# A change to a kernel

A Trainium2 kernel in Tile for eight cores. Each change is traced through the code before it is run; then its result is given, and at the end why.

## The inputs

From the reference program:

~~~python
kernel_name = 'mk_xattn_ffn_d1_seqx_r4_90878f'
~~~

The reference program's inputs, by name, type and shape, before any split over the cores:

~~~text
x: bfloat16 [32, 112, 256]
ctx_768: bfloat16 [32, 375, 192]
L0_xattn_Wq: bfloat16 [256, 1024]
L0_xattn_Wkv: bfloat16 [192, 2048]
L0_xattn_Wproj: bfloat16 [1024, 256]
L0_xattn_bproj: bfloat16 [256]
L0_ffn_gate_w: bfloat16 [256, 8]
L0_ffn_gate_up_w: bfloat16 [8, 256, 1024]
L0_ffn_down_w: bfloat16 [8, 512, 256]
~~~

## The kernel

This version passes the check below.

~~~python
import concourse.bass as bass
import concourse.tile as tile
from concourse import mybir
from concourse.masks import make_identity
F32 = mybir.dt.float32
BF = mybir.dt.bfloat16
ALU = mybir.AluOpType
ACT = mybir.ActivationFunctionType
AX = mybir.AxisListType
PSUM = bass.MemoryType.PSUM
EPS = 1e-5
def input_shard_spec():
    ax = ("core_a", "core_b", "hbm")
    return {"x": (ax, None, None), "ctx_768": (ax, None, None)}
def kernel(tc, ins, outs):
    nc = tc.nc
    x, y = ins["x"], ins["ctx_768"]
    wq, wkv, wpr, bpr = (ins["L0_xattn_" + k] for k in ("Wq", "Wkv", "Wproj", "bproj"))
    wg, wgu, wd = (ins["L0_ffn_" + k] for k in ("gate_w", "gate_up_w", "down_w"))
    out = outs[0]
    NB, Q, D = 4, 112, 256
    T = NB * Q
    with (
        tc.sbuf_pool(name="const", bufs=1) as const,
        tc.sbuf_pool(name="small", bufs=4) as small,
    ):
      with (
        tc.sbuf_pool(name="attn", bufs=1) as attn,
        tc.sbuf_pool(name="work", bufs=3) as work,
        tc.sbuf_pool(name="pp", bufs=18) as pp,
      ):
        x_sb = attn.tile([Q, NB, D], BF, name="x_sb")
        y_sb = attn.tile([125, NB, 576], BF, name="y_sb")
        yr = y[:, :, :].rearrange("b (p j) c -> p b (j c)", j=3)
        xr = x[:, :, :].rearrange("b q d -> q b d")
        wk_sb = attn.tile([128, 3, 1024], BF, name="wk_sb")
        wv_sb = attn.tile([128, 3, 1024], BF, name="wv_sb")
        wkr = wkv[:, 0:1024].rearrange("(s p) n -> p s n", p=64)
        wvr = wkv[:, 1024:2048].rearrange("(s p) n -> p s n", p=64)
        wq_sb = attn.tile([128, 2, 1024], BF, name="wq_sb")
        wpr_sb = attn.tile([128, 8, D], BF, name="wpr_sb")
        bpr_sb = attn.tile([Q, D], BF, name="bpr_sb")
        wg_sb = const.tile([128, 2, 8], BF, name="wg_sb")
        nc.sync.dma_start(out=y_sb[:, 0:2], in_=yr[:, 0:2])
        nc.scalar.dma_start(out=x_sb[:], in_=xr)
        nc.sync.dma_start(out=wk_sb[:64], in_=wkr)
        nc.scalar.dma_start(out=wk_sb[64:], in_=wkr)
        nc.sync.dma_start(out=wq_sb[:], in_=wq[:, :].rearrange("(k p) n -> p k n", p=128))
        nc.sync.dma_start(out=y_sb[:, 2:4], in_=yr[:, 2:4])
        nc.sync.dma_start(out=wv_sb[:64], in_=wvr)
        nc.sync.dma_start(out=wv_sb[64:], in_=wvr)
        nc.sync.dma_start(out=bpr_sb[:], in_=bpr[:].unsqueeze(0).broadcast_to([Q, D]))
        nc.sync.dma_start(out=wpr_sb[:], in_=wpr[:, :].rearrange("(k p) n -> p k n", p=128))
        nc.sync.dma_start(out=wg_sb[:], in_=wg[:, :].rearrange("(k p) n -> p k n", p=128))
        wgu_sb, wd_sb = [], []
        for e in range(8):
            a = const.tile([128, 2, 1024], BF, name=f"wgu{e}")
            b = const.tile([128, 4, D], BF, name=f"wd{e}")
            nc.sync.dma_start(out=a[:], in_=wgu[e].rearrange("(k p) n -> p k n", p=128))
            nc.sync.dma_start(out=b[:], in_=wd[e].rearrange("(k p) n -> p k n", p=128))
            wgu_sb.append(a)
            wd_sb.append(b)
        ident = const.tile([128, 128], BF, name="ident")
        make_identity(nc, ident[:])
        mhalf = const.tile([Q, 1], F32, name="mhalf")
        nc.gpsimd.memset(mhalf[:], -0.5)
        V, A = nc.vector.tensor_copy, nc.scalar.copy
        def layernorm(src, dst):
            st = small.tile([Q, 6], F32, name="st")
            nc.vector.bn_stats(out=st[:], in_=src)
            mv = small.tile([Q, 2], F32, name="mv")
            nc.vector.bn_aggr(out=mv[:], in_=st[:])
            rs = small.tile([Q, 1], F32, name="rs")
            nc.gpsimd.tensor_scalar_add(mv[:, 1:2], mv[:, 1:2], EPS)
            nc.gpsimd.tensor_tensor(rs[:], mv[:, 1:2], mhalf[:], ALU.pow)
            nc.vector.tensor_scalar(dst, src, mv[:, 0:1], rs[:], ALU.subtract, ALU.mult)
        yT = attn.tile([128, 2, 3, 375], BF, name="yT")
        xb = const.tile([Q, NB, D], F32, name="xb")
        xT = attn.tile([128, 2, T], BF, name="xT")
        qT = attn.tile([128, 8, T], BF, name="qT")
        kT = [attn.tile([128, 8, 2, 384], BF, name=f"kT{p}") for p in range(2)]
        vv = [attn.tile([125, 2, 3, 16, 65], BF, name=f"vv{p}") for p in range(2)]
        x1 = const.tile([Q, NB, D], F32, name="x1")
        x1T = const.tile([128, 2, T], BF, name="x1T")
        wts = const.tile([Q, NB, 8], F32, name="wts")
        for p in range(2):
            nc.gpsimd.memset(kT[p][:, :, :, 375:384], 0.0)
            nc.gpsimd.memset(vv[p][:, :, :, :, 64:65], 1.0)
        with (
            tc.tile_pool(name="pair", bufs=3, space=PSUM) as pair,
            tc.tile_pool(name="at", bufs=2, space=PSUM) as at,
            tc.manual_schedule(engines={mybir.EngineType.PE}),
        ):
            def ty(p):
                for s in range(3):
                    ps = at.tile([128, 3, 128], BF, name="ps_at")
                    for j in range(3):
                        for i in range(2):
                            nc.tensor.transpose(ps[64 * i : 64 * i + 64, j, :125], y_sb[:, 2 * p + i, j * 192 + s * 64 : j * 192 + s * 64 + 64], ident[:125, :125])
                    V(yT[:, p, s, :].rearrange("p (j n) -> p j n", j=3), ps[:, :, :125])
            def k_unit(p, c):
                ps = pair.tile([128, 2, 512], F32, name="ps_pair")
                for s in range(3):
                    for i in range(2):
                        r = slice(64 * i, 64 * i + 64)
                        nc.tensor.matmul(ps[:, i, :375], lhsT=wk_sb[r, s, c * 128 : c * 128 + 128], rhs=yT[r, p, s, :], start=s == 0, stop=s == 2)
                A(kT[p][:, c, 0, :375], ps[:, 0, :375])
                V(kT[p][:, c, 1, :375], ps[:, 1, :375])
            def v_unit(p, j, hf):
                ps = pair.tile([128, 2, 512], F32, name="ps_pair")
                for s in range(3):
                    for i in range(2):
                        r = slice(64 * i, 64 * i + 64)
                        nc.tensor.matmul(ps[:125, i, :], lhsT=yT[r, p, s, j * 125 : j * 125 + 125], rhs=wv_sb[r, s, hf * 512 : hf * 512 + 512], start=s == 0, stop=s == 2)
                for i, f in ((0, A), (1, V)):
                    f(vv[p][:, i, j, hf * 8 : hf * 8 + 8, :64], ps[:125, i, :].rearrange("p (h d) -> p h d", d=64))
            def s_unit(b, c):
                s = pair.tile([128, 2, 512], F32, name="ps_pair")
                for j in range(3):
                    for i in range(2):
                        r = slice(64 * i, 64 * i + 64)
                        nc.tensor.matmul(s[:, i, j * Q : j * Q + Q], lhsT=kT[b // 2][r, c, b % 2, j * 125 : j * 125 + 128], rhs=qT[r, c, b * Q : b * Q + Q], start=True, stop=True)
                p = pp.tile([125, 2, 336], BF, name="p")
                nc.scalar.activation(p[:], s[:125, :, :336], ACT.Exp, scale=0.125)
                return p[:].rearrange("p i n -> p (i n)")
            def pv_unit(b, g, ps2, o_sb):
                ob = at.tile([128, 4, 65], F32, name="ps_at")
                for cc in range(2):
                    for i in range(2):
                        h = 4 * g + 2 * cc + i
                        for j in range(3):
                            o0 = i * 336 + j * Q
                            m = min(128, 672 - o0)
                            nc.tensor.matmul(ob[:m, 2 * cc + i, :], lhsT=ps2[cc][:, o0 : o0 + m], rhs=vv[b // 2][:, b % 2, j, h, :], start=j == 0, stop=j == 2)
                rl = small.tile([Q, 4, 1], F32, name="rl")
                nc.vector.reciprocal(rl[:], ob[:Q, :, 64:65])
                nc.vector.tensor_tensor(o_sb[:, 4 * g : 4 * g + 4, :], ob[:Q, :, :64], rl[:].broadcast_to([Q, 4, 64]), ALU.mult)
            def post1(b, o_sb):
                of = o_sb[:].rearrange("q h d -> q (h d)")
                oT = work.tile([128, 8, Q], BF, name="oT")
                ps = at.tile([128, 8, Q], BF, name="ps_at")
                for c in range(8):
                    nc.tensor.transpose(ps[:, c, :], of[:, c * 128 : c * 128 + 128], ident[:Q, :Q])
                V(oT[:], ps[:])
                pr = at.tile([128, D], F32, name="ps_at")
                for c in range(8):
                    nc.tensor.matmul(pr[:Q], lhsT=oT[:, c, :], rhs=wpr_sb[:, c, :], start=c == 0, stop=c == 7)
                nc.vector.tensor_tensor(x1[:, b, :], pr[:Q], xb[:, b, :], ALU.add)
                xn = work.tile([Q, D], BF, name="xn")
                layernorm(x1[:, b, :], xn[:])
                return xn
            def post2(b, xn):
                ps = at.tile([128, 2, Q], BF, name="ps_at")
                for k in range(2):
                    nc.tensor.transpose(ps[:, k, :], xn[:, k * 128 : k * 128 + 128], ident[:Q, :Q])
                V(x1T[:, :, b * Q : b * Q + Q], ps[:])
                lg = at.tile([128, 8], F32, name="ps_at")
                for k in range(2):
                    nc.tensor.matmul(lg[:Q], lhsT=x1T[:, k, b * Q : b * Q + Q], rhs=wg_sb[:, k, :], start=k == 0, stop=k == 1)
                ls = small.tile([Q, 8], F32, name="ls")
                V(ls[:], lg[:Q])
                m8 = small.tile([Q, 8], F32, name="m8")
                nc.vector.max(m8[:], ls[:])
                d12 = small.tile([Q, 1], F32, name="d12")
                nc.vector.tensor_tensor(d12[:], m8[:, 0:1], m8[:, 1:2], ALU.subtract)
                th = small.tile([Q, 1], F32, name="th")
                nc.scalar.activation(th[:], d12[:], ACT.Tanh, scale=0.5)
                w1 = small.tile([Q, 1], F32, name="w1")
                nc.vector.tensor_scalar(w1[:], th[:], 0.5, 0.5, ALU.mult, ALU.add)
                w2 = small.tile([Q, 1], F32, name="w2")
                nc.vector.tensor_scalar(w2[:], th[:], -0.5, 0.5, ALU.mult, ALU.add)
                t1 = small.tile([Q, 8], F32, name="t1")
                nc.vector.tensor_scalar(t1[:], ls[:], m8[:, 0:1], w1[:], ALU.is_equal, ALU.mult)
                t2 = small.tile([Q, 8], F32, name="t2")
                nc.vector.tensor_scalar(t2[:], ls[:], m8[:, 1:2], w2[:], ALU.is_equal, ALU.mult)
                nc.vector.tensor_tensor(wts[:, b, :], t1[:], t2[:], ALU.add)
            ty(0)
            for b in range(NB):
                xn = work.tile([Q, D], BF, name="xn")
                layernorm(x_sb[:, b, :], xn[:])
                ps = at.tile([128, 2, Q], BF, name="ps_at")
                for k in range(2):
                    nc.tensor.transpose(ps[:, k, :], xn[:, k * 128 : k * 128 + 128], ident[:Q, :Q])
                V(xT[:, :, b * Q : b * Q + Q], ps[:])
                nc.gpsimd.tensor_tensor(xb[:, b, :], x_sb[:, b, :], bpr_sb[:], ALU.add)
            for c in range(8):
                k_unit(0, c)
            for c in range(0, 8, 2):
                ps = pair.tile([128, 2, 512], F32, name="ps_pair")
                for i in range(2):
                    for k in range(2):
                        nc.tensor.matmul(ps[:, i, :T], lhsT=wq_sb[:, k, (c + i) * 128 : (c + i) * 128 + 128], rhs=xT[:, k, :], start=k == 0, stop=k == 1)
                (A if c % 4 else V)(qT[:, c : c + 2, :], ps[:, :, :T])
            ty(1)
            P = {}
            osb, xns = {}, {}
            k1 = [lambda c=c: k_unit(1, c) for c in range(8)]
            v0 = [lambda j=j, hf=hf: v_unit(0, j, hf) for hf in range(2) for j in range(3)]
            v1 = [lambda j=j, hf=hf: v_unit(1, j, hf) for hf in range(2) for j in range(3)]
            def pv(b, g):
                if g == 0:
                    osb[b] = work.tile([Q, 16, 64], BF, name="o_sb")
                pv_unit(b, g, [P[b, 2 * g], P[b, 2 * g + 1]], osb[b])
            def p1(b):
                xns[b] = post1(b, osb[b])
            def p2(b):
                post2(b, xns[b])
            def phase(b, units, early):
                n = len(units)
                done = 0
                for c in range(8):
                    P[b, c] = s_unit(b, c)
                    while done < min(n, ((c + 1) * n + 7) // 8):
                        units[done]()
                        done += 1
                    for f in early.get(c, []):
                        f()
            phase(0, v0 + k1[:3], {})
            L = lambda f, *a: lambda: f(*a)
            phase(1, k1[3:], {1: [L(pv, 0, 0)], 3: [L(pv, 0, 1)], 5: [L(pv, 0, 2)], 7: [L(pv, 0, 3)]})
            phase(2, v1[:3], {1: [L(pv, 1, 0), L(p1, 0)], 3: [L(pv, 1, 1)], 5: [L(pv, 1, 2), L(p2, 0)], 7: [L(pv, 1, 3)]})
            phase(3, v1[3:], {1: [L(pv, 2, 0), L(p1, 1)], 3: [L(pv, 2, 1)], 5: [L(pv, 2, 2), L(p2, 1)], 7: [L(pv, 2, 3)]})
            pv(3, 0)
            p1(2)
            pv(3, 1)
            pv(3, 2)
            p2(2)
            pv(3, 3)
            p1(3)
            p2(3)
      with tc.sbuf_pool(name="late", bufs=1) as late, tc.sbuf_pool(name="work2", bufs=3, reuse_waits="tile") as work:
        res = late.tile([Q, NB, D], BF, name="res")
        with tc.tile_pool(name="mm", bufs=8, space=PSUM) as mm:
            for e in range(8):
                h = work.tile([128, 4, T], BF, name="h")
                for f in range(4):
                    g = mm.tile([128, T], F32, name="ps_mm")
                    u = mm.tile([128, T], F32, name="ps_mm")
                    for k in range(2):
                        nc.tensor.matmul(g[:], lhsT=wgu_sb[e][:, k, f * 128 : f * 128 + 128], rhs=x1T[:, k, :], start=k == 0, stop=k == 1)
                    for k in range(2):
                        nc.tensor.matmul(u[:], lhsT=wgu_sb[e][:, k, 512 + f * 128 : 640 + f * 128], rhs=x1T[:, k, :], start=k == 0, stop=k == 1)
                    sg = work.tile([128, T], BF, name="sg")
                    nc.scalar.activation(sg[:], g[:], ACT.Silu)
                    nc.vector.tensor_tensor(h[:, f, :], u[:], sg[:], ALU.mult)
                for b in range(NB):
                    yp = mm.tile([128, D], F32, name="ps_mm")
                    for f in range(4):
                        nc.tensor.matmul(yp[:Q], lhsT=h[:, f, b * Q : b * Q + Q], rhs=wd_sb[e][:, f, :], start=f == 0, stop=f == 3)
                    dst = x1[:, b, :] if e < 7 else res[:, b, :]
                    nc.vector.scalar_tensor_tensor(dst, yp[:Q], wts[:, b, e : e + 1], x1[:, b, :], ALU.mult, ALU.add)
        every = late.tile([Q, 8, NB, D], BF, name="every")
        with tc.collective(replica_groups=[list(range(8))], shared_outs=[every[:]], sems=1) as cc:
            (recv,) = cc.sems
            cc.remote_dma_broadcast_einops(every[:], res[:], remote_sem=recv, repeat="R p b f -> S p R b f")
            cc.wait_inc(recv, 16, acquire=[every[:]])
        nc.sync.dma_start(out=out[:, :, :].rearrange("(r b) q d -> q r b d", r=8), in_=every[:])
~~~

## The check

Each version is built for the chip and then run in the instruction-level simulator with its race detector on. The run must end, and the outputs must be finite and agree with the reference within bounds. A version can fail by a data race, a semaphore race, a deadlock, NaN or inf, wrong values, a read of memory that it has not written, or a refusal by the build. The simulator fills memory that was never written with NaN and refuses most reads of bytes that still belong to an earlier tile. Tile gives a tile its slot at its first write; tiles of one tag take their slots in the order in which the code first writes them, while other ready work may be reordered; a deadlock over slots is found when the kernel is built. The race detector takes semaphore waits and drains, with what follows from them, as order. Queue order serves between TensorE's matmuls and transposes, except in the row-tile case below; on another engine it does not order a compute instruction's write after an earlier compute instruction's read, whatever the distance. It also counts as data races, when nothing orders them, two engines on one PSUM bank and 32-partition quadrant, reads included; two matmuls from different row tiles of one tiling mode into one bank and quadrant; and two Pool instructions in which different Q7 cores both read or both write the same 16 partitions, the cores being counted from each operand's start partition. A wait on an engine's compute instruction covers its earlier compute instructions. Most reads of SBUF or PSUM bytes last written under another tensor's name are refused, padding included.

## Change 1, to the kernel above

~~~diff
--- before.py
+++ after.py
@@ -1,7 +1,8 @@
 import concourse.bass as bass
 import concourse.tile as tile
 from concourse import mybir
-from concourse.masks import make_identity
+from concourse.dve_ops import TENSOR_MUL_SAT
+from concourse.masks import make_identity, make_upper_triangular
 F32 = mybir.dt.float32
 BF = mybir.dt.bfloat16
 ALU = mybir.AluOpType
@@ -9,6 +10,12 @@
 AX = mybir.AxisListType
 PSUM = bass.MemoryType.PSUM
 EPS = 1e-5
+ET = mybir.EngineType
+I32 = mybir.dt.int32
+F16 = mybir.dt.float16
+U32 = mybir.dt.uint32
+CAP = 224
+BIG = 3.0e38
 def input_shard_spec():
     ax = ("core_a", "core_b", "hbm")
     return {"x": (ax, None, None), "ctx_768": (ax, None, None)}
@@ -27,7 +34,8 @@
       with (
         tc.sbuf_pool(name="attn", bufs=1) as attn,
         tc.sbuf_pool(name="work", bufs=3) as work,
-        tc.sbuf_pool(name="pp", bufs=18) as pp,
+        tc.sbuf_pool(name="pp", bufs=17) as pp,
+        tc.sbuf_pool(name="late", bufs=1) as late,
       ):
         x_sb = attn.tile([Q, NB, D], BF, name="x_sb")
         y_sb = attn.tile([125, NB, 576], BF, name="y_sb")
@@ -42,13 +50,15 @@
         bpr_sb = attn.tile([Q, D], BF, name="bpr_sb")
         wg_sb = const.tile([128, 2, 8], BF, name="wg_sb")
         nc.sync.dma_start(out=y_sb[:, 0:2], in_=yr[:, 0:2])
+        nc.scalar.dma_start(out=wk_sb[:64, :, :512], in_=wkr[:, :, :512])
+        nc.sync.dma_start(out=wk_sb[64:, :, :512], in_=wkr[:, :, :512])
         nc.scalar.dma_start(out=x_sb[:], in_=xr)
-        nc.sync.dma_start(out=wk_sb[:64], in_=wkr)
-        nc.scalar.dma_start(out=wk_sb[64:], in_=wkr)
-        nc.sync.dma_start(out=wq_sb[:], in_=wq[:, :].rearrange("(k p) n -> p k n", p=128))
-        nc.sync.dma_start(out=y_sb[:, 2:4], in_=yr[:, 2:4])
+        nc.sync.dma_start(out=wk_sb[:64, :, 512:], in_=wkr[:, :, 512:])
+        nc.sync.dma_start(out=wk_sb[64:, :, 512:], in_=wkr[:, :, 512:])
+        nc.scalar.dma_start(out=wq_sb[:], in_=wq[:, :].rearrange("(k p) n -> p k n", p=128))
         nc.sync.dma_start(out=wv_sb[:64], in_=wvr)
         nc.sync.dma_start(out=wv_sb[64:], in_=wvr)
+        nc.sync.dma_start(out=y_sb[:, 2:4], in_=yr[:, 2:4])
         nc.sync.dma_start(out=bpr_sb[:], in_=bpr[:].unsqueeze(0).broadcast_to([Q, D]))
         nc.sync.dma_start(out=wpr_sb[:], in_=wpr[:, :].rearrange("(k p) n -> p k n", p=128))
         nc.sync.dma_start(out=wg_sb[:], in_=wg[:, :].rearrange("(k p) n -> p k n", p=128))
@@ -64,6 +74,16 @@
         make_identity(nc, ident[:])
         mhalf = const.tile([Q, 1], F32, name="mhalf")
         nc.gpsimd.memset(mhalf[:], -0.5)
+        tri = const.tile([Q, Q], BF, name="tri")
+        make_upper_triangular(nc, tri[:], 1.0, diag=False)
+        ones = const.tile([Q, Q], BF, name="ones")
+        nc.gpsimd.memset(ones[:], 1.0)
+        iof = const.tile([Q, 448], F32, name="iof")
+        nc.gpsimd.iota(iof[:], pattern=[[1, 448]], base=0, channel_multiplier=0, allow_small_or_imprecise_dtypes=True)
+        io448 = const.tile([Q, 448], F16, name="io448")
+        nc.gpsimd.tensor_copy(io448[:], iof[:])
+        io1 = const.tile([Q, CAP], BF, name="io1")
+        nc.gpsimd.tensor_scalar_add(io1[:], iof[:, :CAP], 1.0)
         V, A = nc.vector.tensor_copy, nc.scalar.copy
         def layernorm(src, dst):
             st = small.tile([Q, 6], F32, name="st")
@@ -81,8 +101,13 @@
         kT = [attn.tile([128, 8, 2, 384], BF, name=f"kT{p}") for p in range(2)]
         vv = [attn.tile([125, 2, 3, 16, 65], BF, name=f"vv{p}") for p in range(2)]
         x1 = const.tile([Q, NB, D], F32, name="x1")
-        x1T = const.tile([128, 2, T], BF, name="x1T")
-        wts = const.tile([Q, NB, 8], F32, name="wts")
+        xnk = const.tile([128, NB, D], BF, name="xnk")
+        nc.gpsimd.memset(xnk[96:128], 0.0)
+        pd = const.tile([128, 2, 8, CAP], BF, name="pd")
+        nc.gpsimd.memset(pd[96:128], 0.0)
+        sc = const.tile([Q, NB, 16], BF, name="sc")
+        oh = const.tile([Q, NB, 2, 8], F32, name="oh")
+        w12 = const.tile([Q, NB, 2], F32, name="w12")
         for p in range(2):
             nc.gpsimd.memset(kT[p][:, :, :, 375:384], 0.0)
             nc.gpsimd.memset(vv[p][:, :, :, :, 64:65], 1.0)
@@ -135,45 +160,178 @@
                 rl = small.tile([Q, 4, 1], F32, name="rl")
                 nc.vector.reciprocal(rl[:], ob[:Q, :, 64:65])
                 nc.vector.tensor_tensor(o_sb[:, 4 * g : 4 * g + 4, :], ob[:Q, :, :64], rl[:].broadcast_to([Q, 4, 64]), ALU.mult)
-            def post1(b, o_sb):
-                of = o_sb[:].rearrange("q h d -> q (h d)")
-                oT = work.tile([128, 8, Q], BF, name="oT")
+            def post_t(b):
+                of = osb[b][:].rearrange("q h d -> q (h d)")
+                oT[b] = work.tile([128, 8, Q], BF, name="oT")
                 ps = at.tile([128, 8, Q], BF, name="ps_at")
                 for c in range(8):
                     nc.tensor.transpose(ps[:, c, :], of[:, c * 128 : c * 128 + 128], ident[:Q, :Q])
-                V(oT[:], ps[:])
+                A(oT[b][:], ps[:])
+            def post_p(b):
                 pr = at.tile([128, D], F32, name="ps_at")
                 for c in range(8):
-                    nc.tensor.matmul(pr[:Q], lhsT=oT[:, c, :], rhs=wpr_sb[:, c, :], start=c == 0, stop=c == 7)
+                    nc.tensor.matmul(pr[:Q], lhsT=oT[b][:, c, :], rhs=wpr_sb[:, c, :], start=c == 0, stop=c == 7)
                 nc.vector.tensor_tensor(x1[:, b, :], pr[:Q], xb[:, b, :], ALU.add)
-                xn = work.tile([Q, D], BF, name="xn")
-                layernorm(x1[:, b, :], xn[:])
-                return xn
-            def post2(b, xn):
+                layernorm(x1[:, b, :], xnk[:Q, b, :])
+            def post_x(b):
                 ps = at.tile([128, 2, Q], BF, name="ps_at")
                 for k in range(2):
-                    nc.tensor.transpose(ps[:, k, :], xn[:, k * 128 : k * 128 + 128], ident[:Q, :Q])
-                V(x1T[:, :, b * Q : b * Q + Q], ps[:])
+                    nc.tensor.transpose(ps[:, k, :], xnk[:Q, b, k * 128 : k * 128 + 128], ident[:Q, :Q])
+                xt2[b] = work.tile([128, 2, Q], BF, name="xt2")
+                V(xt2[b][:], ps[:])
+            def post_r(b):
                 lg = at.tile([128, 8], F32, name="ps_at")
                 for k in range(2):
-                    nc.tensor.matmul(lg[:Q], lhsT=x1T[:, k, b * Q : b * Q + Q], rhs=wg_sb[:, k, :], start=k == 0, stop=k == 1)
+                    nc.tensor.matmul(lg[:Q], lhsT=xt2[b][:, k, :], rhs=wg_sb[:, k, :], start=k == 0, stop=k == 1)
                 ls = small.tile([Q, 8], F32, name="ls")
                 V(ls[:], lg[:Q])
                 m8 = small.tile([Q, 8], F32, name="m8")
                 nc.vector.max(m8[:], ls[:])
+                ix = small.tile([Q, 8], U32, name="ix")
+                nc.vector.max_index(ix[:], m8[:], ls[:])
+                ixf = small.tile([Q, 2], F32, name="ixf")
+                V(ixf[:], ix[:, 0:2])
+                i8 = iof[:, 0:8]
+                gt = small.tile([Q, 8], F32, name="gt")
+                for k in range(2):
+                    nc.vector.tensor_scalar(oh[:, b, k, :], i8, ixf[:, k : k + 1], None, ALU.is_equal)
+                nc.vector.tensor_scalar(gt[:], i8, ixf[:, 0:1], None, ALU.is_gt)
+                nc.vector.tensor_tensor(sc[:, b, 0:8], oh[:, b, 0, :], oh[:, b, 1, :], ALU.add)
+                nc.vector.scalar_tensor_tensor(sc[:, b, 8:16], i8, ixf[:, 1:2], gt[:], ALU.is_gt, ALU.add)
                 d12 = small.tile([Q, 1], F32, name="d12")
                 nc.vector.tensor_tensor(d12[:], m8[:, 0:1], m8[:, 1:2], ALU.subtract)
                 th = small.tile([Q, 1], F32, name="th")
                 nc.scalar.activation(th[:], d12[:], ACT.Tanh, scale=0.5)
-                w1 = small.tile([Q, 1], F32, name="w1")
-                nc.vector.tensor_scalar(w1[:], th[:], 0.5, 0.5, ALU.mult, ALU.add)
-                w2 = small.tile([Q, 1], F32, name="w2")
-                nc.vector.tensor_scalar(w2[:], th[:], -0.5, 0.5, ALU.mult, ALU.add)
-                t1 = small.tile([Q, 8], F32, name="t1")
-                nc.vector.tensor_scalar(t1[:], ls[:], m8[:, 0:1], w1[:], ALU.is_equal, ALU.mult)
-                t2 = small.tile([Q, 8], F32, name="t2")
-                nc.vector.tensor_scalar(t2[:], ls[:], m8[:, 1:2], w2[:], ALU.is_equal, ALU.mult)
-                nc.vector.tensor_tensor(wts[:, b, :], t1[:], t2[:], ALU.add)
+                nc.gpsimd.tensor_scalar(w12[:, b, 0:1], th[:], 0.5, 0.5, ALU.mult, ALU.add)
+                nc.gpsimd.tensor_scalar(w12[:, b, 1:2], th[:], -0.5, 0.5, ALU.mult, ALU.add)
+            def route(g):
+                b0, b1 = 2 * g, 2 * g + 1
+                rp = at.tile([128, 3, 16], F32, name="ps_at")
+                mm = lambda o, l, r, st, sp_: nc.tensor.matmul(o, lhsT=l[:], rhs=r, start=st, stop=sp_)
+                sl, cu = slice(0, 8), slice(8, 16)
+                mm(rp[:Q, 2, :], ones, sc[:, b0, :], True, False)
+                mm(rp[:Q, 2, :], ones, sc[:, b1, :], False, True)
+                mm(rp[:Q, 0, sl], tri, sc[:, b0, sl], True, True)
+                mm(rp[:Q, 1, sl], tri, sc[:, b1, sl], True, False)
+                mm(rp[:Q, 1, sl], ones, sc[:, b0, sl], False, True)
+                mm(rp[:Q, 0, cu], tri, sc[:, b0, sl], True, False)
+                mm(rp[:Q, 0, cu], ones, sc[:, b0, cu], False, False)
+                mm(rp[:Q, 0, cu], ones, sc[:, b1, cu], False, True)
+                mm(rp[:Q, 1, cu], tri, sc[:, b1, sl], True, False)
+                mm(rp[:Q, 1, cu], ones, sc[:, b0, sl], False, False)
+                mm(rp[:Q, 1, cu], ones, sc[:, b0, cu], False, False)
+                mm(rp[:Q, 1, cu], ones, sc[:, b1, cu], False, True)
+                cn = small.tile([1, 16], I32, name="cn")
+                nc.vector.tensor_scalar_max(cn[:, 0:8], rp[0:1, 2, 0:8], 1.0)
+                V(cn[:, 8:16], rp[0:1, 2, 8:16])
+                rk = small.tile([Q, 2, 8], F32, name="rk")
+                nc.vector.scalar_tensor_tensor(rk[:], rp[:Q, 0:2, 0:8], 1.0, sc[:, b0 : b0 + 2, 0:8], ALU.add, ALU.mult)
+                po = small.tile([Q, 2, 2, 8], F32, name="po")
+                for k in range(2):
+                    nc.vector.tensor_tensor(po[:, :, k, :], rp[:Q, 0:2, 8:16], oh[:, b0 : b0 + 2, k, :], ALU.mult)
+                ps = small.tile([Q, 2, 2], F32, name="pos")
+                nc.vector.tensor_reduce(ps[:], po[:], AX.X, ALU.add)
+                for e in range(8):
+                    for t in range(2):
+                        nc.vector.tensor_scalar(pd[:Q, t, e, :], io1[:], rk[:, t, e : e + 1], None, ALU.is_equal)
+                pw = pws[g]
+                for t in range(2):
+                    pa, pb = pabs[t]
+                    for k, p in ((0, pa), (1, pb)):
+                        nc.vector.tensor_scalar(p, io448[:], ps[:, t, k : k + 1], w12[:, b0 + t, k : k + 1], ALU.is_equal, ALU.mult)
+                    nc.vector.tensor_tensor(pw[:, t, :], pa, pb, ALU.add)
+                return cn, pw
+            def moe(g, cn, pw):
+                b0 = 2 * g
+                _, nn = nc.values_load_multi_w_load_instructions(cn[0:1, 0:8], engines=[ET.PE, ET.Activation, ET.DVE], min_val=1, max_val=CAP, skip_runtime_bounds_check_because="counts of the tokens of one group")
+                _, off = nc.values_load_multi_w_load_instructions(cn[0:1, 8:16], engines=[ET.Activation], min_val=0, max_val=448, skip_runtime_bounds_check_because="counts of the tokens of one group")
+                rp_, ra, rv = [], [], []
+                for e in range(8):
+                    i = 8 * g + e
+                    rp_.append(nc.tensor.shape_register(i))
+                    ra.append(nc.scalar.shape_register(i))
+                    rv.append(nc.vector.shape_register(i))
+                xg, h = {}, {}
+                yT = yTs[g]
+                def disp(e):
+                    n = nn[e]
+                    nc.tensor.move_shape([rp_[e]], [[(1, n)]])
+                    nc.vector.move_shape([rv[e]], [[(1, n), (256, 2)]])
+                    nc.scalar.move_shape([ra[e]], [[(1, n), (256, 2)]])
+                    ps = at.tile([128, 2, 256], F32, name="ps_at")
+                    for d in range(2):
+                        for t in range(2):
+                            nc.tensor.matmul(ps[:, d, :CAP].shape_from_register(rp_[e]), lhsT=xnk[:, b0 + t, d * 128 : d * 128 + 128], rhs=pd[:, t, e, :].shape_from_register(rp_[e]), start=t == 0, stop=t == 1)
+                    xg[e] = xgs[e % 2]
+                    nc.vector.tensor_copy(xg[e][:, :, :CAP].shape_from_register(rv[e]), ps[:, :, :CAP].shape_from_register(rv[e]))
+                def gu(e, hf):
+                    if hf == 0:
+                        h[e] = hs[e % 2]
+                    ps = pair.tile([128, 2, 512], F32, name="ps_pair")
+                    pv4 = ps[:].rearrange("p a (f n) -> p a f n", f=2)
+                    for a in range(2):
+                        for fi in range(2):
+                            f = 2 * hf + fi
+                            for k in range(2):
+                                c0 = a * 512 + f * 128
+                                nc.tensor.matmul(pv4[:, a, fi, :CAP].shape_from_register(rp_[e]), lhsT=wgu_sb[e][:, k, c0 : c0 + 128], rhs=xg[e][:, k, :CAP].shape_from_register(rp_[e]), start=k == 0, stop=k == 1)
+                    sg = sgs[(2 * e + hf) % 3]
+                    nc.scalar.activation(sg[:, :, :CAP].shape_from_register(ra[e]), pv4[:, 0, :, :CAP].shape_from_register(ra[e]), ACT.Silu)
+                    nc.vector.custom_op(TENSOR_MUL_SAT, out=h[e][:, 2 * hf : 2 * hf + 2, :CAP].shape_from_register(rv[e]), in0=pv4[:, 1, :, :CAP].shape_from_register(rv[e]), in1=sg[:, :, :CAP].shape_from_register(rv[e]), s0=BIG, s1=-BIG)
+                def down(e):
+                    ps = at.tile([128, 2, 256], F32, name="ps_at")
+                    for d in range(2):
+                        for f in range(4):
+                            nc.tensor.matmul(ps[:, d, :CAP].shape_from_register(rp_[e]), lhsT=wd_sb[e][:, f, d * 128 : d * 128 + 128], rhs=h[e][:, f, :CAP].shape_from_register(rp_[e]), start=f == 0, stop=f == 3)
+                    A(yT[:, :, bass.ds(off[e], CAP)], ps[:, :, :CAP])
+                disp(0)
+                yield
+                for e in range(8):
+                    if e < 7:
+                        disp(e + 1)
+                    gu(e, 0)
+                    yield
+                    gu(e, 1)
+                    if e > 0:
+                        down(e - 1)
+                    yield
+                pt_ps = at.tile([128, 4, 2, Q], BF, name="ps_at")
+                for t in range(2):
+                    for st in range(4):
+                        nc.tensor.transpose(pt_ps[:Q, st, t, :], pw[:, t, st * Q : st * Q + Q], ident[:Q, :Q])
+                pt = pts[g]
+                V(pt, pt_ps[:Q])
+                down(7)
+                yield
+                y_ps = at.tile([128, 4, D], BF, name="ps_at")
+                for st in range(4):
+                    for d in range(2):
+                        nc.tensor.transpose(y_ps[:Q, st, d * 128 : d * 128 + 128], yT[:, d, st * Q : st * Q + Q], ident[:])
+                y2 = y2s[g]
+                A(y2[:, 0:2], y_ps[:Q, 0:2])
+                V(y2[:, 2:4], y_ps[:Q, 2:4])
+                yield
+                rs = late.tile([Q, 2, D], BF, name=f"res{g}")
+                for t in range(2):
+                    cps = at.tile([128, D], F32, name="ps_at")
+                    for st in range(4):
+                        nc.tensor.matmul(cps[:Q], lhsT=pt[:, st, t, :], rhs=y2[:, st, :], start=st == 0, stop=st == 3)
+                    nc.vector.tensor_tensor(rs[:, t, :], cps[:Q], x1[:, b0 + t, :], ALU.add)
+                res.append(rs)
+            oT, xt2, res = {}, {}, []
+            k0 = kT[0][:].rearrange("p c i n -> p (c i n)")
+            v0f = vv[0][:Q].rearrange("p a b c d -> p (a b c d)")
+            hs = [k0[:, 1024 * i : 1024 * i + 1024].rearrange("p (f n) -> p f n", n=256) for i in range(2)]
+            xgs = [k0[:, 2048 + 512 * i : 2560 + 512 * i].rearrange("p (f n) -> p f n", n=256) for i in range(2)]
+            sgs = [k0[:, 3072 + 512 * i : 3584 + 512 * i].rearrange("p (f n) -> p f n", n=256) for i in range(3)]
+            yTs = [k0[:, 4608:5952].rearrange("p (d n) -> p d n", d=2), wq_sb[:].rearrange("p k n -> p (k n)")[:, :1344].rearrange("p (d n) -> p d n", d=2)]
+            pts = [v0f[:, 896 * i : 896 * i + 896].rearrange("p (s t q) -> p s t q", t=2, q=Q) for i in range(2)]
+            pws = [v0f[:, 1792 + 896 * i : 2688 + 896 * i].rearrange("p (t n) -> p t n", t=2) for i in range(2)]
+            y2s = [v0f[:, 3584 + 1024 * i : 4608 + 1024 * i].rearrange("p (s d) -> p s d", d=D) for i in range(2)]
+            wkf = wk_sb[:Q].rearrange("p s n -> p (s n)")
+            pabs = [[wkf[:, 448 * (2 * t + k) : 448 * (2 * t + k) + 448] for k in range(2)] for t in range(2)]
+            evs = [kT[1][:Q].rearrange("p c i n -> p (c i n)"), vv[1][:Q].rearrange("p a b c d -> p (a b c d)")]
+            evs = [v[:, :4096].rearrange("p (r b f) -> p r b f", r=8, b=2) for v in evs]
             ty(0)
             for b in range(NB):
                 xn = work.tile([Q, D], BF, name="xn")
@@ -193,7 +351,7 @@
                 (A if c % 4 else V)(qT[:, c : c + 2, :], ps[:, :, :T])
             ty(1)
             P = {}
-            osb, xns = {}, {}
+            osb = {}
             k1 = [lambda c=c: k_unit(1, c) for c in range(8)]
             v0 = [lambda j=j, hf=hf: v_unit(0, j, hf) for hf in range(2) for j in range(3)]
             v1 = [lambda j=j, hf=hf: v_unit(1, j, hf) for hf in range(2) for j in range(3)]
@@ -201,10 +359,6 @@
                 if g == 0:
                     osb[b] = work.tile([Q, 16, 64], BF, name="o_sb")
                 pv_unit(b, g, [P[b, 2 * g], P[b, 2 * g + 1]], osb[b])
-            def p1(b):
-                xns[b] = post1(b, osb[b])
-            def p2(b):
-                post2(b, xns[b])
             def phase(b, units, early):
                 n = len(units)
                 done = 0
@@ -215,43 +369,42 @@
                         done += 1
                     for f in early.get(c, []):
                         f()
+            L = lambda f, *a: lambda: f(*a)
             phase(0, v0 + k1[:3], {})
-            L = lambda f, *a: lambda: f(*a)
             phase(1, k1[3:], {1: [L(pv, 0, 0)], 3: [L(pv, 0, 1)], 5: [L(pv, 0, 2)], 7: [L(pv, 0, 3)]})
-            phase(2, v1[:3], {1: [L(pv, 1, 0), L(p1, 0)], 3: [L(pv, 1, 1)], 5: [L(pv, 1, 2), L(p2, 0)], 7: [L(pv, 1, 3)]})
-            phase(3, v1[3:], {1: [L(pv, 2, 0), L(p1, 1)], 3: [L(pv, 2, 1)], 5: [L(pv, 2, 2), L(p2, 1)], 7: [L(pv, 2, 3)]})
+            phase(2, v1[:3], {1: [L(pv, 1, 0), L(post_t, 0)], 3: [L(pv, 1, 1), L(post_p, 0)], 5: [L(pv, 1, 2)], 6: [L(post_x, 0)], 7: [L(pv, 1, 3), L(post_r, 0)]})
+            phase(3, v1[3:], {0: [L(post_t, 1)], 1: [L(pv, 2, 0), L(post_p, 1)], 3: [L(pv, 2, 1), L(post_x, 1)], 4: [L(post_r, 1)], 5: [L(pv, 2, 2)], 6: [], 7: [L(pv, 2, 3)]})
+            r0 = route(0)
+            post_t(2)
             pv(3, 0)
-            p1(2)
+            post_p(2)
             pv(3, 1)
+            G = moe(0, *r0)
+            step = lambda n=1: [next(G, None) for _ in range(n)]
+            step(1)
             pv(3, 2)
-            p2(2)
+            step(1)
             pv(3, 3)
-            p1(3)
-            p2(3)
-      with tc.sbuf_pool(name="late", bufs=1) as late, tc.sbuf_pool(name="work2", bufs=3, reuse_waits="tile") as work:
-        res = late.tile([Q, NB, D], BF, name="res")
-        with tc.tile_pool(name="mm", bufs=8, space=PSUM) as mm:
-            for e in range(8):
-                h = work.tile([128, 4, T], BF, name="h")
-                for f in range(4):
-                    g = mm.tile([128, T], F32, name="ps_mm")
-                    u = mm.tile([128, T], F32, name="ps_mm")
-                    for k in range(2):
-                        nc.tensor.matmul(g[:], lhsT=wgu_sb[e][:, k, f * 128 : f * 128 + 128], rhs=x1T[:, k, :], start=k == 0, stop=k == 1)
-                    for k in range(2):
-                        nc.tensor.matmul(u[:], lhsT=wgu_sb[e][:, k, 512 + f * 128 : 640 + f * 128], rhs=x1T[:, k, :], start=k == 0, stop=k == 1)
-                    sg = work.tile([128, T], BF, name="sg")
-                    nc.scalar.activation(sg[:], g[:], ACT.Silu)
-                    nc.vector.tensor_tensor(h[:, f, :], u[:], sg[:], ALU.mult)
-                for b in range(NB):
-                    yp = mm.tile([128, D], F32, name="ps_mm")
-                    for f in range(4):
-                        nc.tensor.matmul(yp[:Q], lhsT=h[:, f, b * Q : b * Q + Q], rhs=wd_sb[e][:, f, :], start=f == 0, stop=f == 3)
-                    dst = x1[:, b, :] if e < 7 else res[:, b, :]
-                    nc.vector.scalar_tensor_tensor(dst, yp[:Q], wts[:, b, e : e + 1], x1[:, b, :], ALU.mult, ALU.add)
-        every = late.tile([Q, 8, NB, D], BF, name="every")
-        with tc.collective(replica_groups=[list(range(8))], shared_outs=[every[:]], sems=1) as cc:
-            (recv,) = cc.sems
-            cc.remote_dma_broadcast_einops(every[:], res[:], remote_sem=recv, repeat="R p b f -> S p R b f")
-            cc.wait_inc(recv, 16, acquire=[every[:]])
-        nc.sync.dma_start(out=out[:, :, :].rearrange("(r b) q d -> q r b d", r=8), in_=every[:])
+            post_x(2)
+            step(1)
+            post_t(3)
+            post_r(2)
+            step(1)
+            post_p(3)
+            step(5)
+            post_x(3)
+            step(1)
+            post_r(3)
+            step(4)
+            r1 = route(1)
+            step(20)
+            for _ in moe(1, *r1):
+                pass
+        for g in range(2):
+            every = evs[g]
+            with tc.collective(replica_groups=[list(range(8))], shared_outs=[every], sems=1) as cc:
+                (recv,) = cc.sems
+                cc.remote_dma_broadcast_einops(every, res[g][:], remote_sem=recv, repeat="R p b f -> S p R b f")
+                cc.wait_inc(recv, 16, acquire=[every])
+            for b, eng in ((0, nc.sync), (1, nc.scalar)):
+                eng.dma_start(out=out[:, :, :].rearrange("(r g b) q d -> g b q r d", r=8, g=2)[g, b], in_=every[:, :, b, :])
~~~

### Trace

1. Hunks in order.
   - Imports: `TENSOR_MUL_SAT`, `make_upper_triangular`, and constants such as `CAP = 224`.
   - Pools: `pp` goes from 18 to 17 slots; `late` opens beside `attn`.
   - Loads: `wk_sb` is split by column halves; the queue of `wq_sb` and the place of `y_sb[:, 2:4]` change.
   - Constants: `tri`, `ones`, `iof`, `io448`, `io1` are added.
   - Buffers: `x1T` and `wts` go; `xnk`, `pd`, `sc`, `oh`, `w12` come.
   - `post1`/`post2` become `post_t`, `post_p`, `post_x`, `post_r`; `route` and `moe` are new, with shape registers and runtime counts. Views of `kT[0]`, `vv[0]`, `wk_sb`, `wq_sb` become scratch; `kT[1]` and `vv[1]` become receive buffers.
   - The schedule interleaves `moe(0)` with the last attention work; the dense FFN goes; two collectives replace one.

2. Loads. The two column halves and two partition halves of `wk_sb` cover all 128 × 3 × 1024 elements. `k_unit(0, c)` with c below 4 reads columns below 512, and c from 4 reads the rest. Both parts are written under `wk_sb`, and Tile generates the waits. This closes.

3. Can 17 `pp` slots jam? Phase 0 writes 8 tiles. At c=1 of phase 1 there are 10 live, and `pv(0, 0)` consumes 2. At c=3 the count again reaches 10, then falls. At the end of phase 3, 8 remain for `pv(3, *)`. The peak is 10. `pair` takes 3 × 2 banks and `at` 2, so all 8 PSUM banks are used and none exceeded.

4. SBUF space, roughly: const 70,880 bytes, attn 90,644, work 14,400, pp 22,848, late 2,048, small about 2,500. The sum is near 203,300 against about 212,800 usable bytes. It fits with over 9 KiB left.

5. Zero padding. `xnk[96:128]` and `pd[96:128]` are memset, then rows 96 to 111 are overwritten through `[:Q]`. The dispatch matmul contracts all 128 rows; rows 112 to 127 are zero in both operands. They are written before the read under the same names. This closes.

6. Route arithmetic. `rp` is 192 bytes in one bank. Its groups run one after another: row 2 ends with `False, True` before row 0 starts, and so on. A later `start` clears bits but not data, as the Trainium skill's PSUM page states, and no group is reopened after another's start. This closes.
   - `sc[8:16]` counts choices with an expert index below e, so the summed value in `cn[:, 8:16]` is the starting offset of e. Group totals are 224 × 2 = 448 slots, and a single expert receives at most 224.
   - `io1` reaches 224, exact in bf16; `io448` reaches 447, exact in fp16. A rank of zero never matches `io1`, which begins at 1.
   - A zero count is raised to 1; its column is all zero in `pd`, and its output slot is overwritten by a later expert or lies at 448 or above.

7. Scratch views. `k0` has 8 × 2 × 384 = 6144 elements: `hs` 0–2048, `xgs` 2048–3072, `sgs` 3072–4608, `yTs[0]` 4608–5952. `v0f` has 6240: `pts` to 1792, `pws` to 3584, `y2s` to 5632. `pabs` needs 1792 of 3072. The views keep the owning tile's name, so Tile sees reuse against earlier attention reads. The last uses of `kT[0]` are in phase 1 and of `vv[0]` in phase 2, both traced before `route(0)`. No overlap between live views appears.

8. Dynamic shapes in `disp`. With n = `nn[e]`, matmul writes columns 0 to n−1 of `ps[:, d, :CAP]`. The copy to `xg` uses `rv[e]` = `[(1, n), (256, 2)]`: the same n columns in each half, stride 256 matching both `ps` and `xg`. Every read is of a written column.

9. Dynamic shapes in `gu`. Matmuls write n columns of each 256-wide quarter. The Silu reads `pv4[:, 0, :, :CAP]` through `ra[e]`, and the DVE op reads through `rv[e]`, so again only n columns each. The DVE op has one PSUM input and one SBUF input, which the PSUM page allows. `h` and `sg` hold n valid columns. Semantics of `TENSOR_MUL_SAT` are not printed; the bounds `BIG` and `-BIG` suggest a product with a harmless clamp.

10. `down`. The matmul output is `ps[:, d, :CAP].shape_from_register(rp_[e])`, so only n columns of each 256-column half are written. The evacuation is `A(yT[:, :, bass.ds(off[e], CAP)], ps[:, :, :CAP])`, with no shape register on either operand. It reads all 224 columns per half. Are columns n to 223 written by this tile?
    - Eight experts share 448 assignments, so the mean n is 56. With n = 56 the copy reads 56 written columns and 168 others per half, in all 128 partitions.
    - No memset of `ps` precedes the matmuls. `start=f == 0` clears written-bits over the bank but leaves data alone.
    - `ps` is a new tile of tag `ps_at` in a 2-slot pool. The slot's earlier holder, such as a `disp`, `pv_unit` or `post_*` tile, wrote those bytes. They still belong to an earlier tile or were never written in the bank.

11. Could the design make the extra columns harmless? In values, yes: expert e+1 writes from `off[e+1] = off[e] + count`, covering the excess, and expert 7's excess lies from column 448 up, inside the 672-wide `yT` and never transposed (`st` stops at 448). So the final numbers would not be wrong. The check refuses the read itself, however, and states no exemption for data that is later overwritten. Only n = 224 for every expert would avoid it, which 448 assignments over eight experts cannot give.

12. Step 10 leaned on an average; the bound is stronger. At most two experts can reach 224 in one group, so at least six of the `down` calls in `moe(0)` read past their written columns, whatever the routing. The fault does not depend on schedule.

13. Remaining places. `y_ps` takes 4 × 256 bf16 = 2 KiB, one bank; `pt_ps` takes 1792 bytes. `yT` columns 0–447 are all filled with valid expert output before the final transposes. `res0` and `res1` are separate tiles. `evs` hold 8 × 2 × 256 = 4096 of 6144 and 6240 elements, and each collective acquires its own buffer. GpSimd's new ops touch SBUF only. No earlier fault is seen.

14. Weighing. Values, slots, bank budget and space hold by the counts above. The fixed-width evacuation in `down` reads PSUM columns that its own tile did not write, on every schedule and routing. It is first met in `moe(0)`, once attention has finished. The residual doubt is whether the simulator credits register-shaped matmuls with their full static `:CAP` extent; no printed line says so. Forecast: a refused read of another tile's PSUM bytes.

Verdict before the run: it reads memory that it has not written, or goes out of bounds (chance of passing: 24 in 100).

### Result

The version read memory that it had not written, or went out of bounds.

~~~text
concourse.bass_interp.WorkerFailure: Worker process crashed during simulation: 1 (exit code 1), 2 (exit code 1), 3 (exit code 1), 4 (exit code 1), 5 (exit code 1), 6 (exit code 1), 7 (exit code 1), 8 (exit code 1)
Worker 1 raised RuntimeError: Attempt to read data for psum tensor ps_at_1535 (id: 113) accessed memory that's potentially conflicting with
- ps_at_1439 (line 166, id: 107)
(The other workers' errors are in this exception's `raised`, and on stderr.)
~~~

## Trying a fix

Step 10 found it: in `down`, `A` reads all 224 columns of `ps_at_1535`. The named bytes are still those of `ps_at_1439`, the `post_t` tile of line 166. A repair must fill columns n to 223; `ra[e]` steps 256 between halves, while `yT` steps 672.

~~~diff
--- before.py
+++ after.py
@@ -281,4 +281,5 @@
                 def down(e):
                     ps = at.tile([128, 2, 256], F32, name="ps_at")
+                    nc.vector.memset(ps[:, :, :CAP], 0.0)
                     for d in range(2):
                         for f in range(4):
~~~

The memset writes every byte that `A` reads under the new tile's name. The matmuls then overwrite the first n columns, since `start` clears written-bits and no data; the rest stays zero and is overwritten in `yT` or lies past 447. Space and slot counts do not change. The tile's first write moves from TensorE to VectorE, which Tile has to order with the slot's release. Later places, chiefly group 1 and the two collectives, have not yet run and are the larger doubt. Chance of passing: 76 in 100.

The patched version passed the check.

The run confirms that filling the surplus columns is enough, and that no second fault shows, the collectives included; the patched version was not run on a chip. The memset cures the read, since every column that `A` takes is now written under its own tile. It adds an order: the matmuls of `down`, which already waited for `h` from VectorE, now also wait for the memset. The sentence above that a repair must fill columns n to 223 is too strong. The other place to mend is the evacuation, which could read only n columns through a shape register for each operand, since `ps` steps 256 and `yT` steps 672, or through one copy per half; this was not run.

## Why change 1 failed

The rule is the check's: most reads of bytes that still belong to an earlier tile are refused, this evacuation's among them, even where the value is later overwritten. Before the change the FFN's matmuls and evacuations had static widths: `yp[:Q]` was both what was written and what was read.

A chip likely gives right sums without the patch, not run: each excess is overwritten by the next expert or lies from column 448 up, which `st * Q` never reads. Only the checker objects.

The trace in hindsight. Step 10 decided it. Step 11 rightly separated harmless values from the refused read. Step 12's bound holds: 448 / 224 = 2, so at least six calls in each group overread. The results settle the doubt in step 14: register-shaped matmuls are not credited with their full `:CAP` extent. Step 9 rested on a guess about `TENSOR_MUL_SAT`, whose body is not printed; the patched version keeps that operation and passes.

To carry over. When the writes of a tile take their width from a register, check that every read of that tile stays within the columns written, or that the other columns it reads were written under that tile before the read, even if the values copied from them are overwritten later.
